# A change to a kernel

A Trainium2 kernel in raw Bass. Each change is traced through the code before it is run; then its result is given, and at the end why.

## The inputs

From the reference program:

~~~python
kernel_name = 'mk_macaron_d1_jaxref_r8_d13f30'
~~~

The reference program's inputs, by name, type and shape:

~~~text
L0_attn_inputs: float32 [4, 256, 512]
L0_attn_conv_w: float32 [3, 512, 384]
L0_attn_conv_b: float32 [384]
L0_attn_wq: float32 [128, 16, 64]
L0_attn_bq: float32 [16, 64]
L0_attn_wk: float32 [128, 16, 64]
L0_attn_bk: float32 [16, 64]
L0_attn_wv: float32 [128, 16, 64]
L0_attn_bv: float32 [16, 64]
L0_attn_wo: float32 [16, 64, 128]
L0_attn_bo: float32 [128]
L0_attn_proj_w: float32 [128, 512]
L0_attn_proj_b: float32 [512]
L0_ffn_w1: float32 [1792, 512]
L0_ffn_mean_w1: float32 [1792, 512]
L0_ffn_w2: float32 [512, 1792]
L0_ffn_mean_w2: float32 [512, 1792]
L0_ffn_w3: float32 [1792, 512]
L0_ffn_mean_w3: float32 [1792, 512]
~~~

## The kernel

This version passes the check below. Parts that the changes do not touch are left out, as marked.

~~~python
from contextlib import ExitStack
import concourse.bass as bass
from concourse import mybir
F32 = mybir.dt.float32
F32R = mybir.dt.float32r
I32 = mybir.dt.int32
I8 = mybir.dt.int8
ALU = mybir.AluOpType
ACT = mybir.ActivationFunctionType
AX_X = mybir.AxisListType.X
P = 128
BANK = 512
TOK = 1024
DM = 512
INTER = 1792
SEQS = 4
SEQ = TOK // SEQS
HALF = 512
KT = DM // P
NT = INTER // P
HT = HALF // P
W = 128
HEADS = 16
DH = 64
HD = HEADS * DH
BLK = 128
TAPS = 3
NEG = -1e30
EPS = 1e-5
RSQRT_MAGIC = float(0x5F3759DF)
RING = 4
CH1 = NT // 2
DIFF_DVE = (5, 6)
PREFETCH = 4
SCALE = DH ** -0.5
CONV_OUT = 3 * W
AW = TAPS * KT * CONV_OUT // BANK + 2 * HD // BANK
ST = SEQ // P
MT = HD // P
GH = 8
UNITS = ST * HEADS // GH
B_CONV, B_Q, B_K, B_V, B_O = 0, 3, 3 + MT, 3 + 2 * MT, 3 + 3 * MT
F_X, F_C, F_Q, F_K, F_V, FRONT = 0, 2, 5, 9, 13, 14
def at_least(eng, sem, value):
    if not (isinstance(value, int) and value <= 0):
        eng.wait_ge(sem, value)
def macaron(nc, x_in, w_in, base_in, attw_in, bias_in, projb_in, scratch, out):
    with ExitStack() as ctx:
        def at(name, shape, offset, dt=F32):
            return nc.alloc_sbuf_tensor_at(name, [P] + shape, dt, offset=offset)
        def sem(name):
            return ctx.enter_context(nc.semaphore(name))
        COMMON = 640
        x = at("x", [TOK // P, DM], COMMON)
        o = COMMON + 4 * TOK // P * DM
        ident = at("ident", [P], o)
        ones = at("ones", [P], o + 512)
        stats = at("stats", [HT, 6], o + 1024)
        newton = at("newton", [HT], o + 1120)
        varep = at("varep", [HT], o + 1152)
        mv = at("mv", [2 * HT, 2], o + 1184)
        rstd = at("rstd", [2 * HT], o + 1504)
        abs_sum = at("abs_sum", [3, NT], o + 1248)
        abs_tot = at("abs_tot", [3], o + 1440)
        coeff = at("coeff", [3], o + 1472)
        ident_r = at("ident_r", [P], o + 1536, F32R)
        mask_r = at("mask_r", [4, BLK], o + 2048, F32R)
        projb = at("projb", [DM], o + 4096)
        bias = at("bias", [B_O + 1], o + 6144)
        o = COMMON + 22656
        w13_h = at("w13_h", [2, 2, 512], o, F32R)
        w13_l = at("w13_l", [2, 2, 512], o + 8192, F32R)
        w2_h = at("w2_h", [2, DM], o + 16384, F32R)
        w2_l = at("w2_l", [2, DM], o + 20480, F32R)
        hid = at("hid", [2, HALF], o + 24576)
        hid_h = at("hid_h", [2, HALF], o + 28672, F32R)
        hid_l = at("hid_l", [2, HALF], o + 32768, F32R)
        xT_h = at("xT_h", [KT, HALF], o + 36864, F32R)
        xT_l = at("xT_l", [KT, HALF], o + 45056, F32R)
        WTS = o + 53248
        wts = at("wts", [3, NT, 512], WTS)
        R3 = WTS + 4 * NT * 3 * 512
        sgn = at("sgn", [3, NT, 512], R3, I8)
        gates = at("gates", [NT, HALF], R3 + 21504)
        raw = at("raw", [RING, 1024], R3 + 50176)
        xn = [at("xn_a", [HT, DM], R3 + 21504), at("xn_b", [HT, DM], R3 + 57344)]
        mask_f = at("mask_f", [4, BLK], R3 + 21504 + 4 * 512 * (NT - 1))
        aw_h = at("aw_h", [AW, BANK], R3, F32R)
        aw_l = at("aw_l", [AW, BANK], R3 + 26624, F32R)
        aw_raw = at("aw_raw", [2, BANK], R3 + 53248)
        a = COMMON + 22656
        probs = at("probs", [2, GH * BLK], a)
        pT_h = at("pT_h", [2, 4 * BLK], a + 8192, F32R)
        pT_l = at("pT_l", [2, 4 * BLK], a + 12288, F32R)
        pw_h = at("pw_h", [DM], a + 16384, F32R)
        pw_l = at("pw_l", [DM], a + 18432, F32R)
        qT_h = at("qT_h", [MT, SEQ], a + 20480, F32R)
        qT_l = at("qT_l", [MT, SEQ], a + 28672, F32R)
        kT_h = at("kT_h", [MT, SEQ], a + 36864, F32R)
        kT_l = at("kT_l", [MT, SEQ], a + 45056, F32R)
        a, b, c = (WTS + (m * NT + PREFETCH) * 2048 for m in range(3))
        xp_h = at("xp_h", [KT, SEQ + 2], a, F32R)
        xp_l = at("xp_l", [KT, SEQ + 2], a + 4128, F32R)
        mraw = [at("mraw_0", [2, BANK], R3 + 61440), at("mraw_1", [2, BANK], a + 8256)]
        cT_h = at("cT_h", [2, SEQ], a + 12352, F32R)
        cT_l = at("cT_l", [2, SEQ], a + 14400, F32R)
        cv = at("cv", [SEQ], a + 16448)
        vt_h = at("vt_h", [ST, W], a + 17472, F32R)
        vt_l = at("vt_l", [ST, W], a + 18496, F32R)
        m_h = at("m_h", [HEADS, W], b, F32R)
        m_l = at("m_l", [HEADS, W], b + 8192, F32R)
        yT_h = at("yT_h", [SEQ], b + 16384, F32R)
        yT_l = at("yT_l", [SEQ], b + 17408, F32R)
        row_max = at("row_max", [2, GH], b + 18432)
        neg_max = at("neg_max", [2, GH], b + 18496)
        row_sum = at("row_sum", [2, GH], b + 18560)
        inv_sum = at("inv_sum", [2, GH], b + 18624)
        out_bias = at("out_bias", [1], b + 18688)
        zT_h = at("zT_h", [2, 4, ST, BLK], c, F32R)
        zT_l = at("zT_l", [2, 4, ST, BLK], c + 8192, F32R)
        xs = at("xs", [ST, DM], R3 + 57344)
        def columns(part, first, n):
            return part[:, :, :].rearrange("p c n -> p (c n)")[:, first:first + n]
        def conv_w(part, tap, k, m):
            return columns(part, (tap * KT + k) * CONV_OUT + m * W, W)
        K_COL = TAPS * KT * CONV_OUT
        Q_COL = K_COL + HD
        bank = [ctx.enter_context(nc.psum_tensor(f"bank{i}", [P, BANK], F32)) for i in range(8)]
        ps_gate, ps_up, acc = bank[0:2], bank[2:4], bank[4:8]
        ps_xT = bank[0:4]
        ps_total = bank[4]
        ps_front, ps_y, ps_turn, ps_score = bank[0:3], bank[3], bank[4:6], bank[6:8]
        ps_m = [bank[2], bank[3], bank[2], bank[3]]
        x_loaded = [sem("x_loaded_a"), sem("x_loaded_b")]
        raw_loaded = [sem(f"raw_loaded{i}") for i in range(RING)]
        diff_done = sem("diff_done")
        dve_diff = sem("dve_diff")
        sign_done = sem("sign_done")
        abs_done = sem("abs_done")
        tot_ready = sem("tot_ready")
        tot_sum = sem("tot_sum")
        const_ready = sem("const_ready")
        dve_chain = sem("dve_chain")
        xn_ready = sem("xn_ready")
        xT_done = sem("xT_done")
        xT_hi = sem("xT_hi")
        xT_lo = sem("xT_lo")
        w1_formed = sem("w1_formed")
        w3_formed = sem("w3_formed")
# ... lines 150 to 181 left out
        front_done = sem("front_done")
        front_hi = sem("front_hi")
        front_lo = sem("front_lo")
        score_done = sem("score_done")
        max_found = sem("max_found")
# ... lines 187 to 201 left out
        def chunk_slot(k):
            return k % RING, k // RING + 1
        def pool_diffs(k):
            return k + 1 - sum(1 for c in DIFF_DVE if c < k)
        def ring_steps(eng, body):
            for t in range(4):
                body(t, t, 0)
            with eng.Fori(0, (NT - 6) // 4) as j:
                for q in range(4):
                    body(j * 4 + (4 + q), 4 + q, j)
            for t in range(NT - 2, NT):
                body(t, t, 0)
        def tile_of(m, i):
            return wts[:, m, bass.ds(i, 1), :].rearrange("p a n -> p (a n)")
        def small_chunk(m, tt, j):
            k = CH1 + (m - 1) * NT + tt
            return k % RING, j + (k // RING + 1)
        def before(m):
            return CH1 + (m - 1) * NT
        def split_of(f):
            return f + 1 if f < F_C + 2 else f
# ... lines 223 to 225 left out
            def load_chunk1(k):
                at_least(sp, abs_done, k - RING + 1)
                at_least(sp, sign_done, k - RING + 1)
                slot, _ = chunk_slot(k)
                sp.dma_start(raw[:, slot, :], w_in[:, 1024 * k:1024 * (k + 1)]).then_inc(raw_loaded[slot], 16)
                sp.dma_start(wts[:, 0, 2 * k:2 * k + 2, :].rearrange("p t n -> p (t n)"),
                             base_in[:, 1024 * k:1024 * (k + 1)]).then_inc(raw_loaded[slot], 16)
            def load_small_chunk(m, t, tt, j):
                if m == 1:
                    at_least(sp, abs_done, t + (before(m) - RING + 1))
                at_least(sp, sign_done, t + (before(m) - RING + 1))
                slot, _ = small_chunk(m, tt, j)
                cols = bass.ds(t * 512 + m * NT * 512, 512)
                sp.dma_start(raw[:, slot, 0:512], w_in[:, cols]).then_inc(raw_loaded[slot], 16)
                sp.dma_start(tile_of(m, t), base_in[:, cols]).then_inc(raw_loaded[slot], 16)
            def load_attw_chunk(c, slot):
                at_least(sp, aw_hi, c - 1)
                at_least(sp, aw_lo, c - 1)
                sp.dma_start(aw_raw[:, slot, :], attw_in[:, bass.ds(c * BANK, BANK)]).then_inc(aw_loaded[slot], 16)
            def load_attw(c0, c1, first):
                if first:
                    sp.wait_ge(sign_done, before(3))
                for c in range(c0, c0 + 2):
                    load_attw_chunk(c, c % 2)
                with sp.Fori(1, (c1 - c0) // 2) as j:
                    for q in range(2):
                        load_attw_chunk(j * 2 + (c0 + q), (c0 + q) % 2)
                if (c1 - c0) % 2:
                    load_attw_chunk(c1 - 1, (c1 - 1) % 2)
            def load_formed(i, slot, j):
                at_least(sp, w_loaded[slot], j * 16)
                sp.dma_start(wts[:, :, bass.ds(i, 1), :].rearrange("p a b n -> p a (b n)"),
                             scratch[:, bass.ds(i * 1536, 1536)].rearrange("p (a n) -> p a n", a=3)
                             ).then_inc(w_loaded[slot], 16)
# ... lines 260 to 291 left out
        def _(pool):
# ... lines 293 to 307 left out
            def small_diff(m, t, tt, j):
                slot, use = small_chunk(m, tt, j)
                pool.wait_ge(raw_loaded[slot], use * 32)
                pool.tensor_tensor(raw[:, slot, 0:512], raw[:, slot, 0:512], tile_of(m, t),
                                   ALU.subtract).then_inc(diff_done, 1)
            for m in (1, 2):
                ring_steps(pool, lambda t, tt, j: small_diff(m, t, tt, j))
            pool.wait_ge(small_loaded, 32)
            with pool.Fori(0, SEQS) as s:
                pool.wait_ge(xs_ready, s + 1)
                for t in range(ST):
# ... lines 319 to 321 left out
        def _(act):
            def sign1(k):
                if k in DIFF_DVE:
                    act.wait_ge(dve_diff, DIFF_DVE.index(k) + 1)
                else:
                    act.wait_ge(diff_done, pool_diffs(k))
                slot, _ = chunk_slot(k)
                act.activation(sgn[:, 0, 2 * k:2 * k + 2, :],
                               raw[:, slot, :].rearrange("p (t n) -> p t n", t=2), ACT.Sign).then_inc(sign_done, 1)
            def small_sign(m, t, tt, j):
                act.wait_ge(diff_done, t + (before(m) - len(DIFF_DVE) + 1))
                r = raw[:, small_chunk(m, tt, j)[0], 0:512]
                ins = act.activation(sgn[:, m, bass.ds(t, 1), :].rearrange("p a n -> p (a n)"), r, ACT.Sign)
                if m == 2:
                    ins = act.activation(r, r, ACT.Abs, accum_out=abs_sum[:, 2, bass.ds(t, 1)])
                ins.then_inc(sign_done, 1)
            def xT_high(p, first=0, last=KT):
                for k in range(first, last):
                    act.wait_ge(xT_done, KT * p + k + 1)
                    act.activation(xT_h[:, k, :], ps_xT[k][:, :], ACT.Copy).then_inc(xT_hi, 1)
            def early_high(m, t, tt):
                n = m * NT + tt
                act.wait_ge((w1_formed, w3_formed)[m], t + 1)
                at_least(act, early_done, t + (m * NT - 3))
                act.activation(w13_h[:, n % 2, n // 2 % 2, :], tile_of(m, t), ACT.Copy).then_inc(w13_hi, 1)
            def silu_store(t, tt):
                act.wait_ge(early_done, t + 1)
                act.activation(gates[:, bass.ds(t, 1), :].rearrange("p a n -> p (a n)"), bank[tt % 4][:, :],
                               ACT.Silu).then_inc(silu_done, 1)
            def w13_high(i, base, b):
                at_least(act, up_done, i + (base - NT - 1))
                act.activation(w13_h[:, b, :, :], wts[:, 0:2, bass.ds(i, 1), :].rearrange("p a b n -> p a (b n)"),
                               ACT.Copy).then_inc(w13_hi, 1)
            def w2_high(i, base, b, first):
                if first:
                    act.wait_ge(w2_formed, i + 1)
                at_least(act, down_done, i + (base - 1))
                act.activation(w2_h[:, b, :], tile_of(2, i), ACT.Copy).then_inc(w2_hi, 1)
            def hid_high(i, base, b, first):
                act.wait_ge(hid_ready, i + (base + 1))
                at_least(act, down_done, i + (base - 1))
                src = gates[:, bass.ds(i, 1), :].rearrange("p a n -> p (a n)") if first else hid[:, b, :]
                act.activation(hid_h[:, b, :], src, ACT.Copy).then_inc(hid_hi, 1)
            def silu(i, base, b):
                act.wait_ge(gate_done, i + (base - NT + 1))
                at_least(act, hid_lo, i + (base - 1))
                act.activation(hid[:, b, :], ps_gate[b][:, :], ACT.Silu).then_inc(silu_done, 1)
            def attw_high(c, slot, use):
                act.wait_ge(aw_loaded[slot], use * 16)
                act.activation(aw_h[:, bass.ds(c, 1), :].rearrange("p a n -> p (a n)"), aw_raw[:, slot, :],
                               ACT.Copy).then_inc(aw_hi, 1)
# ... lines 373 to 394 left out
            def next_half(p):
                w2_high(0, NT * p, 0, False)
                xT_high(p)
                w13_high(1, NT * p, 1)
# ... lines 399 to 406 left out
            def gate_step(t, tt, j):
                early_high(0, t, tt)
                small_sign(1, t, tt, j)
                if tt >= 2:
                    silu_store(t - 2, tt - 2)
            def up_step(t, tt, j):
                early_high(1, t, tt)
                if isinstance(t, int) and t < 2:
                    silu_store(NT - 2 + t, NT - 2 + t)
                small_sign(2, t, tt, j)
            ring_steps(act, gate_step)
            ring_steps(act, up_step)
            def down_step(i, b):
                hid_high(i, 0, b, True)
                w2_high(i, 0, b, True)
# ... lines 422 to 431 left out
            def high(out, in_, bias_column=None):
                if bias_column is None:
                    return act.activation(out, in_, ACT.Copy)
                return act.activation(out, in_, ACT.Identity, bias=bias_column)
            def front(n, f):
                act.wait_ge(front_done, n * FRONT + (f + 1))
                src = ps_front[f % 3]
                if f < F_C:
                    ins = high(xp_h[:, 2 * f:2 * f + 2, 1:SEQ + 1], src[:, :].rearrange("p (k n) -> p k n", k=2))
                elif f < F_Q:
                    m = f - F_C
                    ins = high(cT_h[:, m, :], src[:, 0:SEQ], bias[:, B_CONV + m:B_CONV + m + 1])
                elif f < F_V:
                    part, col = (qT_h, B_Q) if f < F_K else (kT_h, B_K)
                    for e in range(2):
                        m = (f - F_Q) % 4 * 2 + e
                        ins = high(part[:, m, :], src[:, e * SEQ:(e + 1) * SEQ], bias[:, col + m:col + m + 1])
                else:
                    ins = high(vt_h[:, :, :].rearrange("p b n -> p (b n)"), src[:, 0:SEQ])
                ins.then_inc(front_hi, 1)
# ... lines 452 to 461 left out
            def probs_high(s, u):
                for e in range(2):
                    act.wait_ge(turn_done, s * 2 * UNITS + (2 * u + e + 1))
                    high(pT_h[:, e, :], ps_turn[e][:, :]).then_inc(turn_hi, 1)
            def z_high(s, u):
                for e in range(2):
                    act.wait_ge(z_done, s * 2 * UNITS + (2 * u + e + 1))
                    high(zT_h[:, e, :, u % ST, :], ps_turn[e][:, :].rearrange("p (k n) -> p k n", k=4)).then_inc(z_hi, 1)
            def y_high(s):
                act.wait_ge(y_done, s + 1)
                high(yT_h[:, :], ps_y[:, 0:SEQ], out_bias[:, :]).then_inc(y_hi, 1)
            def attend(s, n, after):
                def fronts(first, last):
                    if n is not None:
                        for f in range(first, last):
                            front(n, f)
# ... lines 478 to 496 left out
                z_high(s, 3)
                fronts(F_K + 3, F_V)
                y_high(s)
                fronts(F_V, FRONT)
                if after is not None:
                    for f in range(F_X, F_C):
                        front(after, f)
            act.wait_ge(w_saved, 16 * NT)
            act.wait_ge(w2_lo, 2 * NT)
            act.wait_ge(small_loaded, 32)
            for f in range(F_X, F_C):
                front(0, f)
            for q in range(4):
                act.wait_ge(m_done, q + 1)
                high(m_h[:, 4 * q:4 * q + 4, :].rearrange("p a n -> p (a n)"), ps_m[q][:, :]).then_inc(m_hi, 1)
            act.wait_ge(down_done, 2 * NT)
            act.wait_ge(aw_loaded[AW % 2], 16 * (AW // 2 + 1))
            high(pw_h[:, :], aw_raw[:, AW % 2, :]).then_inc(aw_hi, 1)
            for f in range(F_C, FRONT):
                if f != F_C + 2:
                    front(0, f)
            for f in range(F_X, F_C):
                front(1, f)
            act.wait_ge(bias_ready, 1)
            with act.Fori(0, SEQS - 2) as s:
                attend(s, s + 1, s + 2)
            attend(SEQS - 2, SEQS - 1, None)
            attend(SEQS - 1, None, None)
            act.wait_ge(w_loaded[0], 16)
            w13_high(0, 2 * NT, 0)
            xT_high(2, KT - 1)
            act.wait_ge(x_attended, 2 * HT)
            w2_high(0, 2 * NT, 0, False)
            act.wait_ge(w_loaded[1], 16)
            w13_high(1, 2 * NT, 1)
            passes(2, True)
            passes(3, False)
        @block.vector
        def _(dve):
            chain = [0]
            def link(ins):
                chain[0] += 1
                ins.then_inc(dve_chain, 1)
                dve.wait_ge(dve_chain, chain[0])
            def norm_sums(p):
                for t in range(HT):
                    last = dve.bn_stats(stats[:, t, :], x[:, HT * p + t, :])
                link(last)
            def norm_stats(p):
                half = slice(HT * p, HT * (p + 1))
                v, r, w = varep[:, :], rstd[:, half], newton[:, :]
                dve.memset(v, EPS)
                for t in range(HT):
                    last = dve.bn_aggr(mv[:, HT * p + t, :], stats[:, t, :])
                link(last)
                link(dve.tensor_tensor(v, mv[:, half, 1], v, ALU.add))
                link(dve.tensor_scalar(r.bitcast(I32), v.bitcast(I32), -0.5, RSQRT_MAGIC, ALU.mult, ALU.add))
                for _ in range(3):
                    link(dve.scalar_tensor_tensor(out=w, in0=r, scalar=-0.5, in1=r, op0=ALU.mult, op1=ALU.mult))
                    link(dve.tensor_tensor(w, w, v, ALU.mult))
                    link(dve.scalar_tensor_tensor(out=r, in0=w, scalar=1.5, in1=r, op0=ALU.add, op1=ALU.mult))
            def normalise(p, first=0, last=HT):
                for t in range(first, last):
                    i = HT * p + t
                    ins = dve.tensor_scalar(xn[p][:, t, :], x[:, i, :], mv[:, i, 0:1], rstd[:, i:i + 1],
                                            ALU.subtract, ALU.mult)
                if last == HT:
                    ins.then_inc(xn_ready, 1)
            def xT_low(p, first=0, last=KT):
                for k in range(first, last):
                    dve.wait_ge(xT_hi, KT * p + k + 1)
                    dve.tensor_tensor(xT_l[:, k, :], ps_xT[k][:, :], xT_h[:, k, :].bitcast(F32),
                                      ALU.subtract).then_inc(xT_lo, 1)
            def sum_abs1(k):
                slot, use = chunk_slot(k)
                if k in DIFF_DVE:
                    dve.wait_ge(raw_loaded[slot], 32 * use)
                    r = raw[:, slot, :].rearrange("p (t n) -> p t n", t=2)
                    dve.tensor_tensor(r, r, wts[:, 0, 2 * k:2 * k + 2, :], ALU.subtract).then_inc(dve_diff, 1)
                    dve.wait_ge(dve_diff, DIFF_DVE.index(k) + 1)
                else:
                    dve.wait_ge(diff_done, pool_diffs(k))
                dve.tensor_reduce(abs_sum[:, 0, k:k + 1], raw[:, slot, :], AX_X, ALU.add,
                                  apply_absolute_value=True).then_inc(abs_done, 1)
            def small_sum(t, tt, j):
                dve.wait_ge(diff_done, t + (before(1) - len(DIFF_DVE) + 1))
                dve.tensor_reduce(abs_sum[:, 1, bass.ds(t, 1)], raw[:, small_chunk(1, tt, j)[0], 0:512],
                                  AX_X, ALU.add, apply_absolute_value=True).then_inc(abs_done, 1)
            def form(m, i, done):
                dve.scalar_tensor_tensor(out=tile_of(m, i), in0=sgn[:, m, bass.ds(i, 1), :].rearrange("p a n -> p (a n)"),
                                         scalar=coeff[:, m:m + 1], in1=tile_of(m, i), op0=ALU.mult,
                                         op1=ALU.add).then_inc(done, 1)
            def early_low(m, t, tt):
                n = m * NT + tt
                dve.wait_ge(w13_hi, t + (m * NT + 1))
                at_least(dve, early_done, t + (m * NT - 3))
                dve.tensor_tensor(w13_l[:, n % 2, n // 2 % 2, :], tile_of(m, t),
                                  w13_h[:, n % 2, n // 2 % 2, :].bitcast(F32), ALU.subtract).then_inc(w13_lo, 1)
            def w13_low(i, base, b):
                dve.wait_ge(w13_hi, i + (base + NT + 1))
                dve.tensor_tensor(w13_l[:, b, :, :], wts[:, 0:2, bass.ds(i, 1), :].rearrange("p a b n -> p a (b n)"),
                                  w13_h[:, b, :, :].bitcast(F32), ALU.subtract).then_inc(w13_lo, 1)
            def w2_low(i, base, b):
                dve.wait_ge(w2_hi, i + (base + 1))
                dve.tensor_tensor(w2_l[:, b, :], tile_of(2, i),
                                  w2_h[:, b, :].bitcast(F32), ALU.subtract).then_inc(w2_lo, 1)
            def hidden_early(t, tt):
                dve.wait_ge(silu_done, t + 1)
                dve.wait_ge(early_done, t + (NT + 1))
                h = gates[:, bass.ds(t, 1), :].rearrange("p a n -> p (a n)")
                dve.tensor_tensor(h, h, bank[(NT + tt) % 4][:, :], ALU.mult).then_inc(hid_ready, 1)
            def hidden_early_low(i, b):
                dve.wait_ge(hid_hi, i + 1)
                dve.tensor_tensor(hid_l[:, b, :], gates[:, bass.ds(i, 1), :].rearrange("p a n -> p (a n)"),
                                  hid_h[:, b, :].bitcast(F32), ALU.subtract).then_inc(hid_lo, 1)
            def hidden(i, base, b):
                dve.wait_ge(silu_done, i + (base + 1))
                dve.wait_ge(up_done, i + (base - NT + 1))
                h = hid[:, b, :]
                dve.tensor_tensor(h, h, ps_up[b][:, :], ALU.mult).then_inc(hid_ready, 1)
                dve.wait_ge(hid_hi, i + (base + 1))
                dve.tensor_tensor(hid_l[:, b, :], h, hid_h[:, b, :].bitcast(F32), ALU.subtract).then_inc(hid_lo, 1)
            def attw_low(c, slot):
                dve.wait_ge(aw_hi, c + 1)
                high, low = (v[:, bass.ds(c, 1), :].rearrange("p a n -> p (a n)") for v in (aw_h, aw_l))
                dve.tensor_tensor(low, aw_raw[:, slot, :], high.bitcast(F32), ALU.subtract).then_inc(aw_lo, 1)
            def low(out, in_, high, bias_column=None):
                if bias_column is None:
                    return dve.tensor_tensor(out, in_, high.bitcast(F32), ALU.subtract)
                return dve.scalar_tensor_tensor(out=out, in0=in_, scalar=bias_column, in1=high.bitcast(F32),
                                                op0=ALU.add, op1=ALU.subtract)
            def sequence_norm(n):
                for t in range(ST):
                    i = bass.ds(n * ST + t, 1)
                    ins = dve.tensor_scalar(xs[:, t, :], x[:, i, :].rearrange("p a n -> p (a n)"),
                                            mv[:, i, 0:1].rearrange("p a n -> p (a n)"), rstd[:, i],
                                            ALU.subtract, ALU.mult)
                ins.then_inc(xs_ready, 1)
            def front(n, f):
                if f == F_C + 2:
                    dve.wait_ge(front_done, n * FRONT + (f + 1))
                else:
                    dve.wait_ge(front_hi, n * (FRONT - 1) + split_of(f))
                src = ps_front[f % 3]
                if f < F_C:
                    ins = low(xp_l[:, 2 * f:2 * f + 2, 1:SEQ + 1], src[:, :].rearrange("p (k n) -> p k n", k=2),
                              xp_h[:, 2 * f:2 * f + 2, 1:SEQ + 1])
                elif f < F_C + 2:
                    m = f - F_C
                    ins = low(cT_l[:, m, :], src[:, 0:SEQ], cT_h[:, m, :], bias[:, B_CONV + m:B_CONV + m + 1])
                elif f == F_C + 2:
                    ins = dve.tensor_scalar(cv[:, :], src[:, 0:SEQ], bias[:, B_CONV + 2:B_CONV + 3], None, ALU.add)
                elif f < F_V:
                    hi, lo, col = (qT_h, qT_l, B_Q) if f < F_K else (kT_h, kT_l, B_K)
                    for e in range(2):
                        m = (f - F_Q) % 4 * 2 + e
                        ins = low(lo[:, m, :], src[:, e * SEQ:(e + 1) * SEQ], hi[:, m, :], bias[:, col + m:col + m + 1])
                else:
                    ins = low(vt_l[:, :, :].rearrange("p b n -> p (b n)"), src[:, 0:SEQ],
                              vt_h[:, :, :].rearrange("p b n -> p (b n)"))
                ins.then_inc(front_lo, 1)
            def maxima(s, u):
                for e in range(2):
                    dve.wait_ge(score_done, s * 2 * UNITS + (2 * u + e + 1))
                    ins = dve.tensor_reduce(row_max[:, u % 2, 4 * e:4 * e + 4],
                                            ps_score[e][:, :].rearrange("p (k n) -> p k n", k=4), AX_X, ALU.max)
                ins.then_inc(max_found, 1)
                dve.wait_ge(max_found, s * UNITS + (u + 1))
                dve.tensor_scalar(neg_max[:, u % 2, :], row_max[:, u % 2, :], -SCALE, None,
                                  ALU.mult).then_inc(max_ready, 1)
            def probabilities(s, u):
                dve.wait_ge(exp_done, s * 2 * UNITS + (2 * u + 2))
                dve.reciprocal(inv_sum[:, u % 2, :], row_sum[:, u % 2, :]).then_inc(sum_inverted, 1)
                dve.wait_ge(sum_inverted, s * UNITS + (u + 1))
                p = probs[:, u % 2, :].rearrange("p (h n) -> p h n", h=GH)
                dve.tensor_tensor(p, p, inv_sum[:, u % 2, :].unsqueeze(2).broadcast_to([P, GH, BLK]),
                                  ALU.mult).then_inc(norm_done, 1)
            def probs_low(s, u):
                for e in range(2):
                    dve.wait_ge(turn_hi, s * 2 * UNITS + (2 * u + e + 1))
                    low(pT_l[:, e, :], ps_turn[e][:, :], pT_h[:, e, :]).then_inc(turn_lo, 1)
            def z_low(s, u):
                for e in range(2):
                    dve.wait_ge(z_hi, s * 2 * UNITS + (2 * u + e + 1))
                    low(zT_l[:, e, :, u % ST, :], ps_turn[e][:, :].rearrange("p (k n) -> p k n", k=4),
                        zT_h[:, e, :, u % ST, :]).then_inc(z_lo, 1)
            def y_low(s):
                dve.wait_ge(y_hi, s + 1)
                low(yT_l[:, :], ps_y[:, 0:SEQ], yT_h[:, :], out_bias[:, :]).then_inc(y_lo, 1)
            def output(s):
                dve.wait_ge(x_biased, s * ST + ST)
                for b in range(ST):
                    dve.wait_ge(out_done, s * ST + (b + 1))
                    tile = x[:, bass.ds(s * ST + b, 1), :].rearrange("p a n -> p (a n)")
                    dve.tensor_tensor(tile, ps_turn[b][:, :], tile, ALU.add).then_inc(x_attended, 1)
            def attend(s, n, after):
                def fronts(first, last):
                    if n is not None:
                        for f in range(first, last):
                            front(n, f)
                probabilities(s, 0)
                norm_ahead = n is not None and after is None
                if norm_ahead:
                    dve.wait_ge(x_attended, HT)
                    norm_sums(0)
                fronts(F_C, F_C + 1)
                maxima(s, 1)
                probs_low(s, 0)
                if norm_ahead:
                    norm_stats(0)
                probabilities(s, 1)
                fronts(F_C + 1, F_C + 2)
                z_low(s, 0)
                maxima(s, 2)
                probs_low(s, 1)
                fronts(F_C + 2, F_Q)
                probabilities(s, 2)
                z_low(s, 1)
                fronts(F_Q, F_Q + 1)
                maxima(s, 3)
                fronts(F_Q + 1, F_Q + 2)
                probs_low(s, 2)
                probabilities(s, 3)
                fronts(F_Q + 2, F_Q + 3)
                z_low(s, 2)
                fronts(F_Q + 3, F_K + 1)
                probs_low(s, 3)
                if n is None:
                    xT_low(2, 0, KT - 1)
                fronts(F_K + 1, F_K + 3)
                z_low(s, 3)
                fronts(F_K + 3, F_V)
                if after is not None:
                    sequence_norm(after)
                y_low(s)
                fronts(F_V, FRONT)
                if n is not None:
                    maxima(n, 0)
                if after is not None:
                    for f in range(F_X, F_C):
                        front(after, f)
                if norm_ahead:
                    normalise(0)
                if n is None:
                    w13_low(0, 2 * NT, 0)
                    xT_low(2, KT - 1)
                output(s)
            def first_front():
                dve.wait_ge(w_saved, 16 * NT)
                for part in (xp_h, xp_l):
                    for column in (0, SEQ + 1):
                        dve.memset(part[:, :, column:column + 1].bitcast(F32), 0.0)
                for f in range(F_X, F_C):
                    front(0, f)
                for q in range(4):
                    dve.wait_ge(m_hi, q + 1)
                    high, low_part = (v[:, 4 * q:4 * q + 4, :].rearrange("p a n -> p (a n)") for v in (m_h, m_l))
                    low(low_part, ps_m[q][:, :], high).then_inc(m_lo, 1)
            def step(i, base, b, split=True):
                if base == NT:
                    attw_low(i - 1, 1 - b)
                if split:
                    w13_low(i, base, b)
                hidden(i - 1, base, 1 - b)
                w2_low(i, base, b)
            def passes(p, carry_on):
                base = NT * p
                if p == 1:
                    dve.wait_ge(x_updated, HT)
                    norm_sums(0)
                step(1, base, 1, False)
                if p == 2:
                    norm_sums(1)
                with dve.Fori(1, NT // 2) as j:
                    step(j * 2, base, 0)
                    step(j * 2 + 1, base, 1)
                if p == 1:
                    norm_stats(0)
                    sequence_norm(0)
                if p == 2:
                    norm_stats(1)
                    normalise(1)
                if carry_on:
                    w13_low(0, base + NT, 0)
                hidden(NT - 1, base, 1)
                if carry_on:
                    next_half(p + 1)
                if p == 1:
                    first_front()
                update_x(p)
            def next_half(p):
                w2_low(0, NT * p, 0)
                xT_low(p)
                w13_low(1, NT * p, 1)
            def update_x(p):
                for t in range(HT):
                    if t == HT - 1:
                        dve.wait_ge(down_done, NT * (p + 1))
                    else:
                        dve.wait_ge(down_tile, (HT - 1) * p + t + 1)
                    tile = x[:, HT * p % (2 * HT) + t, :]
                    dve.scalar_tensor_tensor(out=tile, in0=acc[t][:, :], scalar=0.5, in1=tile, op0=ALU.mult,
                                             op1=ALU.add).then_inc(x_updated, 1)
            def total(m, n):
                dve.tensor_reduce(abs_tot[:, m:m + 1], abs_sum[:, m, 0:n], AX_X, ALU.add).then_inc(tot_ready, 1)
            def mean(m):
                dve.wait_ge(tot_sum, m + 1)
                link(dve.tensor_scalar(coeff[:, m:m + 1], ps_total[:, m:m + 1], 1.0 / (INTER * DM), None, ALU.mult))
            dve.wait_ge(x_loaded[0], 16)
            norm_sums(0)
            norm_stats(0)
            normalise(0)
            for k in range(CH1):
                sum_abs1(k)
                if k == 2:
                    xT_low(0)
            dve.wait_ge(abs_done, CH1)
            total(0, CH1)
            mean(0)
            dve.wait_ge(sign_done, CH1)
            def gate_step(t, tt, j):
                if tt + 1 < NT:
                    form(0, t + 1, w1_formed)
                early_low(0, t, tt)
                small_sum(t, tt, j)
                if isinstance(t, int) and t == 3:
                    dve.wait_ge(x_loaded[1], 16)
                    norm_sums(1)
            form(0, 0, w1_formed)
            ring_steps(dve, gate_step)
            dve.wait_ge(abs_done, before(2))
            total(1, NT)
            mean(1)
            dve.wait_ge(sign_done, before(2))
            def up_step(t, tt, j):
                if tt + 1 < NT:
                    form(1, t + 1, w3_formed)
                early_low(1, t, tt)
                if tt == NT - 1:
                    dve.wait_ge(sign_done, before(3))
                    total(2, NT)
                if tt >= 2:
                    hidden_early(t - 2, tt - 2)
                if isinstance(t, int) and t == 3:
                    norm_stats(1)
            form(1, 0, w3_formed)
            ring_steps(dve, up_step)
            mean(2)
            hidden_early(NT - 2, NT - 2)
            def down_step(i, b):
                form(2, i, w2_formed)
                hidden_early_low(i, b)
                w2_low(i, 0, b)
            down_step(0, 0)
            hidden_early(NT - 1, NT - 1)
            down_step(1, 1)
            normalise(1, 0, HT // 2)
            with dve.Fori(1, NT // 2) as j:
                down_step(j * 2, 0)
                down_step(j * 2 + 1, 1)
            normalise(1, HT // 2, HT)
            w13_low(0, NT, 0)
            next_half(1)
            update_x(0)
            passes(1, False)
            dve.wait_ge(aw_hi, AW + 1)
            low(pw_l[:, :], aw_raw[:, AW % 2, :], pw_h[:, :]).then_inc(aw_lo, 1)
            dve.wait_ge(small_loaded, 32)
            front(0, F_C)
            dve.wait_ge(x_updated, 2 * HT)
            sequence_norm(1)
            norm_sums(1)
            norm_stats(1)
            front(0, F_C + 1)
            dve.wait_ge(bias_sum, 1)
            dve.tensor_tensor(out_bias[:, :], ps_turn[0][:, 0:1], bias[:, B_O:B_O + 1], ALU.add).then_inc(bias_ready, 1)
            for f in range(F_C + 2, FRONT):
                front(0, f)
            for f in range(F_X, F_C):
                front(1, f)
            maxima(0, 0)
            with dve.Fori(0, SEQS - 2) as s:
                attend(s, s + 1, s + 2)
            attend(SEQS - 2, SEQS - 1, None)
            attend(SEQS - 1, None, None)
            w2_low(0, 2 * NT, 0)
            w13_low(1, 2 * NT, 1)
            passes(2, True)
            passes(3, False)
        @block.tensor
        def _(pe):
            def product3(out, lhs, rhs, start, stop):
                pe.matmul(out, lhs[0], rhs[0], start=start, stop=False)
                pe.matmul(out, lhs[0], rhs[1], start=False, stop=False)
                return pe.matmul(out, lhs[1], rhs[0], start=False, stop=stop)
            def transpose_x(p):
                pe.wait_ge(xn_ready, p + 1)
                if p % 2:
                    pe.wait_ge(silu_done, NT * p)
                    pe.wait_ge(hid_ready, NT * p)
                turn_x(p, 0, KT)
            def turn_x(p, first, last_k):
                for k in range(first, last_k):
                    for t in range(HT):
                        last = pe.transpose(ps_xT[k][:, t * P:(t + 1) * P], xn[p % 2][:, t, k * P:(k + 1) * P],
                                            ident[:, :])
                    last.then_inc(xT_done, 1)
            def width_product(out, b, m):
                for k in range(KT):
                    last = product3(out, [w[:, b, m, k * P:(k + 1) * P] for w in (w13_h, w13_l)],
                                    [v[:, k, :] for v in (xT_h, xT_l)], k == 0, k == KT - 1)
                return last
            def early_product(m, t, tt):
                n = m * NT + tt
                pe.wait_ge(w13_lo, t + (m * NT + 1))
                if m and tt >= 4:
                    pe.wait_ge(hid_ready, t - 3)
                else:
                    at_least(pe, silu_done, t + (m * NT - 3))
                if isinstance(t, int) and t == NT - 2:
                    sum_total(m + 1)
                out = bank[n % 4][:, :]
                for k in range(KT):
                    last = product3(out, [w[:, n % 2, n // 2 % 2, k * P:(k + 1) * P] for w in (w13_h, w13_l)],
                                    [v[:, k, :] for v in (xT_h, xT_l)], k == 0, k == KT - 1)
                last.then_inc(early_done, 1)
            def sum_total(m):
                pe.wait_ge(tot_ready, m + 1)
                pe.matmul(ps_total[:, m:m + 1], ones[:, :], abs_tot[:, m:m + 1],
                          start=True, stop=True).then_inc(tot_sum, 1)
            def gate_up(i, base, b):
                pe.wait_ge(w13_lo, i + (base + NT + 1))
                at_least(pe, silu_done, i + (base - 1))
                width_product(ps_gate[b][:, :], b, 0).then_inc(gate_done, 1)
                at_least(pe, hid_ready, i + (base - 1))
                width_product(ps_up[b][:, :], b, 1).then_inc(up_done, 1)
            def down(i, base, b, start, stop):
                pe.wait_ge(w2_lo, i + (base + 1))
                pe.wait_ge(hid_lo, i + (base + 1))
                if start:
                    at_least(pe, x_updated, HT * (base // NT))
                for t in range(HT):
                    ins = product3(acc[t][:, :], [h[:, b, t * P:(t + 1) * P] for h in (hid_h, hid_l)],
                                    [w[:, b, :] for w in (w2_h, w2_l)], start, stop)
                    if t == HT - 1:
                        ins.then_inc(down_done, 1)
                    elif stop:
                        ins.then_inc(down_tile, 1)
            def passes(p, carry_on):
                base = NT * p
                pe.wait_ge(xT_lo, KT * (p + 1))
                gate_up(0, base, 0)
                gate_up(1, base, 1)
                down(0, base, 0, True, False)
                with pe.Fori(1, NT // 2) as j:
                    gate_up(j * 2, base, 0)
                    down(j * 2 - 1, base, 1, False, False)
                    gate_up(j * 2 + 1, base, 1)
                    down(j * 2, base, 0, False, False)
                if carry_on:
                    transpose_x(p + 1)
                if p == 1:
                    first_front()
                down(NT - 1, base, 1, False, True)
            def front_bank(n, f):
                before = f - 3 if f >= 3 else -1 - (FRONT - 1 - f) % 3
                at_least(pe, front_lo, n * FRONT + (before + 1))
                return ps_front[f % 3]
            def turn_tokens(n):
                pe.wait_ge(xs_ready, n + 1)
                for f in range(F_X, F_C):
                    dst = front_bank(n, f)
                    for k in range(2):
                        for b in range(ST):
                            last = pe.transpose(dst[:, (k * ST + b) * P:(k * ST + b + 1) * P],
                                                xs[:, b, (2 * f + k) * P:(2 * f + k + 1) * P], ident[:, :])
                    last.then_inc(front_done, 1)
            def conv(n, m, first=0, last=KT):
                dst = front_bank(n, F_C + m) if first == 0 else ps_front[(F_C + m) % 3]
                for k in range(first, last):
                    if m == 0:
                        pe.wait_ge(front_lo, n * FRONT + (F_X + k // 2 + 1))
                    for tap in range(TAPS):
                        ins = product3(dst[:, 0:SEQ], [conv_w(w, tap, k, m) for w in (aw_h, aw_l)],
                                       [v[:, k, tap:tap + SEQ] for v in (xp_h, xp_l)],
                                       k == 0 and tap == 0, k == KT - 1 and tap == TAPS - 1)
                if last == KT:
                    ins.then_inc(front_done, 1)
            def heads_of(n, f):
                c, col = (0, Q_COL) if f < F_K else (1, K_COL)
                pe.wait_ge(front_lo, n * FRONT + (F_C + c + 1))
                dst = front_bank(n, f)
                for e in range(2):
                    m = (f - F_Q) % 4 * 2 + e
                    last = product3(dst[:, e * SEQ:(e + 1) * SEQ], [columns(w, col + m * P, P) for w in (aw_h, aw_l)],
                                    [v[:, c, :] for v in (cT_h, cT_l)], True, True)
                last.then_inc(front_done, 1)
            def turn_values(n):
                pe.wait_ge(front_lo, n * FRONT + (F_C + 3))
                dst = front_bank(n, F_V)
                for b in range(ST):
                    last = pe.transpose(dst[:, b * BLK:(b + 1) * BLK], cv[:, b * BLK:(b + 1) * BLK], ident[:, :])
                last.then_inc(front_done, 1)
            def scores(s, u, parities=(0, 1)):
                g, b = u // ST, u % ST
                pe.wait_ge(front_lo, s * FRONT + (F_K + 2 * g + 2))
                for e in parities:
                    rows, dst = slice(e * DH, (e + 1) * DH), ps_score[e]
                    at_least(pe, exp_done, s * 2 * UNITS + (2 * u + e - 1))
                    pe.matmul(dst[:, :], ident_r[:, :], mask_r[:, :, :].rearrange("p a n -> p (a n)"),
                              start=True, stop=False)
                    for k in range(4):
                        last = product3(dst[:, k * BLK:(k + 1) * BLK],
                                        [v[rows, 4 * g + k, b * BLK:(b + 1) * BLK] for v in (qT_h, qT_l)],
                                        [v[rows, 4 * g + k, b * BLK:(b + 1) * BLK] for v in (kT_h, kT_l)],
                                        False, k == 3)
                    last.then_inc(score_done, 1)
            def turn_probs(s, u):
                pe.wait_ge(norm_done, s * UNITS + (u + 1))
                for e in range(2):
                    if u:
                        pe.wait_ge(z_lo, s * 2 * UNITS + (2 * u + e - 1))
                    for k in range(4):
                        last = pe.transpose(ps_turn[e][:, k * BLK:(k + 1) * BLK],
                                            probs[:, u % 2, (4 * e + k) * BLK:(4 * e + k + 1) * BLK], ident[:, :])
                    last.then_inc(turn_done, 1)
            def attended(s, u):
                if u == 0:
                    pe.wait_ge(front_lo, s * FRONT + FRONT)
                for e in range(2):
                    pe.wait_ge(turn_lo, s * 2 * UNITS + (2 * u + e + 1))
                    product3(ps_turn[e][:, :], [v[:, u % ST, :] for v in (vt_h, vt_l)],
                             [v[:, e, :] for v in (pT_h, pT_l)], True, True).then_inc(z_done, 1)
            def group_output(s, g):
                for e in range(2):
                    pe.wait_ge(z_lo, s * 2 * UNITS + (4 * g + 3 + e))
                    for k in range(4):
                        h = GH * g + 4 * e + k
                        last = product3(ps_y[:, 0:SEQ], [v[:, h, :] for v in (m_h, m_l)],
                                        [v[:, e, k, :, :].rearrange("p b n -> p (b n)") for v in (zT_h, zT_l)],
                                        h == 0, h == HEADS - 1)
                if g:
                    last.then_inc(y_done, 1)
            def project(s):
                pe.wait_ge(y_lo, s + 1)
                for b in range(ST):
                    product3(ps_turn[b][:, :], [v[:, b * BLK:(b + 1) * BLK] for v in (yT_h, yT_l)],
                             [v[:, :] for v in (pw_h, pw_l)], True, True).then_inc(out_done, 1)
            def attend(s, n, after):
                ahead = n is not None
                if ahead:
                    conv(n, 0)
                else:
                    pe.wait_ge(xn_ready, 3)
                    turn_x(2, 0, 2)
                scores(s, 1)
                turn_probs(s, 0)
                if ahead:
                    conv(n, 1)
                attended(s, 0)
                if ahead:
                    conv(n, 2, 0, KT // 2)
                scores(s, 2)
                turn_probs(s, 1)
                if ahead:
                    conv(n, 2, KT // 2, KT)
                attended(s, 1)
                if ahead:
                    heads_of(n, F_Q)
                scores(s, 3)
                if ahead:
                    heads_of(n, F_Q + 1)
                turn_probs(s, 2)
                group_output(s, 0)
                attended(s, 2)
                if ahead:
                    for f in range(F_Q + 2, F_K + 2):
                        heads_of(n, f)
                if not ahead:
                    turn_x(2, 2, KT - 1)
                turn_probs(s, 3)
                if ahead:
                    heads_of(n, F_K + 2)
                attended(s, 3)
                if ahead:
                    heads_of(n, F_K + 3)
                if ahead:
                    scores(n, 0, (0,))
                group_output(s, 1)
                if ahead:
                    turn_values(n)
                    scores(n, 0, (1,))
                if after is not None:
                    turn_tokens(after)
                if not ahead:
                    pe.wait_ge(y_lo, s + 1)
                    turn_x(2, KT - 1, KT)
                project(s)
            def first_front():
                pe.wait_ge(silu_done, 2 * NT)
                turn_tokens(0)
                pe.wait_ge(hid_ready, 2 * NT)
                for q in range(4):
                    g, e = q // 2, q % 2
                    rows = slice(e * DH, (e + 1) * DH)
                    pe.wait_ge(mraw_loaded[g], 16)
                    at_least(pe, m_lo, q - 1)
                    for k in range(4):
                        cols = slice(k * W, (k + 1) * W)
                        last = pe.matmul(ps_m[q][:, cols], mraw[g][rows, 0, cols], mraw[g][rows, 1, cols],
                                         start=True, stop=True)
                    last.then_inc(m_done, 1)
            pe.wait_ge(const_ready, 3)
            transpose_x(0)
            sum_total(0)
            pe.wait_ge(xT_lo, KT)
            for m in range(2):
                ring_steps(pe, lambda t, tt, j: early_product(m, t, tt))
# ... lines 1115 to 1139 left out
            scores(0, 0, (1,))
            with pe.Fori(0, SEQS - 2) as s:
                attend(s, s + 1, s + 2)
            attend(SEQS - 2, SEQS - 1, None)
            attend(SEQS - 1, None, None)
            passes(2, True)
            passes(3, False)
def kernel(**inputs):
# ... lines 1148 to 1151 left out
    def inner_cols(w):
        return w.reshape(NT, P, KT, P).transpose(3, 0, 2, 1).reshape(P, NT, DM)
    def inner_rows(w):
        return w.reshape(DM, NT, P).transpose(2, 1, 0)
    def columns(v):
        return v.reshape(-1, P).T
# ... lines 1158 to 1162 left out
    arrays = {
        "x": a["attn_inputs"].reshape(TOK, DM),
        "w": _np.concatenate([inner_cols(a["ffn_w1"]), inner_cols(a["ffn_w3"]), inner_rows(a["ffn_w2"])],
                             axis=1).reshape(P, 3 * NT * DM),
        "base": _np.concatenate([inner_cols(a["ffn_mean_w1"]), inner_cols(a["ffn_mean_w3"]),
                                 inner_rows(a["ffn_mean_w2"])], axis=1).reshape(P, 3 * NT * DM),
        "attw": _np.concatenate([v.reshape(P, -1) for v in attw], axis=1),
        "bias": _np.concatenate(biases, axis=1),
# ... lines 1171 to 1174 left out
    args = [nc.dram_tensor(n, v.shape, F32, kind="ExternalInput").ap() for n, v in arrays.items()]
    scratch = nc.dram_tensor("formed_weights", (P, NT * 3 * DM), F32, kind="Internal").ap()
    out = nc.dram_tensor("out", (TOK, DM), F32, kind="ExternalOutput").ap()
    macaron(nc, *args, scratch, out)
    r = _run(nc, [arrays], core_ids=[0])
    return r.results[0]["out"].reshape(SEQS, SEQ, DM)
~~~

## The check

Each version is built for the chip and then run in the instruction-level simulator with its race detector on. The run must end, and the outputs must be finite and agree with the reference within bounds. A version can fail by a data race, a semaphore race, a deadlock, NaN or inf, wrong values, a read of memory that it has not written, or a refusal by the build. The simulator fills memory that was never written with NaN and refuses most reads of bytes that still belong to an earlier tile.

## Change 1, to the kernel above

~~~diff
--- before.py
+++ after.py
@@ -83,7 +83,8 @@
         sgn = at("sgn", [3, NT, 512], R3, I8)
         gates = at("gates", [NT, HALF], R3 + 21504)
         raw = at("raw", [RING, 1024], R3 + 50176)
-        xn = [at("xn_a", [HT, DM], R3 + 21504), at("xn_b", [HT, DM], R3 + 57344)]
+        xn = [at(f"xn_{p}", [HT, DM], R3 + place)
+              for p, place in enumerate((21504, 57344, 57344, 21504))]
         mask_f = at("mask_f", [4, BLK], R3 + 21504 + 4 * 512 * (NT - 1))
         aw_h = at("aw_h", [AW, BANK], R3, F32R)
         aw_l = at("aw_l", [AW, BANK], R3 + 26624, F32R)
@@ -557,7 +558,7 @@
                     link(dve.scalar_tensor_tensor(out=r, in0=w, scalar=1.5, in1=r, op0=ALU.add, op1=ALU.mult))
             def normalise(p, first=0, last=HT):
                 for t in range(first, last):
-                    i = HT * p + t
+                    i = HT * p % (2 * HT) + t
                     ins = dve.tensor_scalar(xn[p][:, t, :], x[:, i, :], mv[:, i, 0:1], rstd[:, i:i + 1],
                                             ALU.subtract, ALU.mult)
                 if last == HT:
@@ -716,6 +717,8 @@
                 maxima(s, 3)
                 fronts(F_Q + 1, F_Q + 2)
                 probs_low(s, 2)
+                if norm_ahead:
+                    normalise(2)
                 probabilities(s, 3)
                 fronts(F_Q + 2, F_Q + 3)
                 z_low(s, 2)
@@ -735,8 +738,6 @@
                 if after is not None:
                     for f in range(F_X, F_C):
                         front(after, f)
-                if norm_ahead:
-                    normalise(0)
                 if n is None:
                     w13_low(0, 2 * NT, 0)
                     xT_low(2, KT - 1)
@@ -775,7 +776,7 @@
                     sequence_norm(0)
                 if p == 2:
                     norm_stats(1)
-                    normalise(1)
+                    normalise(3)
                 if carry_on:
                     w13_low(0, base + NT, 0)
                 hidden(NT - 1, base, 1)
@@ -898,7 +899,7 @@
             def turn_x(p, first, last_k):
                 for k in range(first, last_k):
                     for t in range(HT):
-                        last = pe.transpose(ps_xT[k][:, t * P:(t + 1) * P], xn[p % 2][:, t, k * P:(k + 1) * P],
+                        last = pe.transpose(ps_xT[k][:, t * P:(t + 1) * P], xn[p][:, t, k * P:(k + 1) * P],
                                             ident[:, :])
                     last.then_inc(xT_done, 1)
             def width_product(out, b, m):
~~~

### Trace

1. Hunks in order.
- `xn` becomes four tensors of 8192 bytes: xn_0 at R3+21504, xn_1 and xn_2 at R3+57344, xn_3 at R3+21504.
- `normalise` takes its x/mv/rstd index modulo 2*HT = 8.
- DVE `attend`: `normalise(2)` is added after `probs_low(s, 2)`, under `norm_ahead`.
- DVE `attend`: `normalise(0)` is removed after the fronts.
- DVE `passes`, p == 2: `normalise(1)` becomes `normalise(3)`.
- PE `turn_x` reads `xn[p]` instead of `xn[p % 2]`.

2. Indices. `HT * p % (2 * HT) + t` gives 0..3 for p=0, 4..7 for p=1, 0..3 for p=2, 4..7 for p=3. `mv` and `rstd` have 8 entries and x has 8 tiles, so all are in range. The split calls `normalise(1, 0, HT // 2)` and `normalise(1, HT // 2, HT)` give tiles 4,5 and 6,7 as before. PE calls are `transpose_x(0)`, p=2 in attend's `turn_x(2, ...)`, and `transpose_x(p + 1)` = 3 in passes(2, True). The p=1 call is not in a printed line; its writer is xn[1], at the old xn_b address. Each reader finds its own writer: xn[2] by normalise(2), xn[3] by normalise(3).

3. Semaphore `xn_ready`. Increments arise only when `last == HT`: 1 after normalise(0), 2 after the second half of normalise(1), 3 after normalise(2), 4 after normalise(3). PE waits `xn_ready, 3` in the final attend, and p + 1 = 4 in transpose_x(3). The increment sits on the last DVE instruction; the Trainium skill's PSUM page states that the VectorE queue is strict FIFO, and its VectorE page says that the next operation is held until the pipe drains. The first three tiles are therefore covered by the fourth's increment. Values are unchanged; only the time of 3 moves.

4. Does normalise(2) overwrite live bytes? It writes R3+57344..65536. Overlapping tensors: `xn_1` (57344..65536), `xs` (57344..61440), `mraw_0` (61440..65536), `raw` (50176..66560). `aw_raw` is 53248..57344, ending exactly where xn_2 starts. AW = 3*4*384/512 + 2*1024/512 = 13, so aw_h is 0..26624 and aw_l 26624..53248: untouched, even though heads_of(3) still reads them.

5. xs: the last write is `sequence_norm(after)` with after=3, in the loop trip s=1. PE reads it in `turn_tokens(3)`, incrementing `front_done`. ACT `front(3, 0..1)` waits for that, and DVE `front(after, f)` waits `front_hi` in the same trip. Thus DVE has passed the last xs read before attend(2, 3, None) starts. The call there has after=None, so no sequence_norm follows to damage xn_2.

6. mraw_0: its printed read by PE, in first_front, comes before `m_done`; ACT waits it, then DVE waits `m_hi`. That is closed long before attend. raw belongs to the weight chunks, all consumed by the sign and sum waits `sign_done, before(3)`. No printed later writer hits 57344..65536 before turn_x(2, KT - 1, KT).

7. Are the inputs of normalise(2) ready? In attend(2), `dve.wait_ge(x_attended, HT)` precedes `norm_sums(0)`, and `norm_stats(0)` follows after probs_low(s, 0); both end in `link`, which waits for completion. normalise(2) comes two probability steps later. It reads x tiles 0..3; output(2) later writes tiles 4,5. Pool's printed lines wait `xs_ready`, and its body is left out, but DVE `output` for s=0,1 waited `x_biased` up to 4 before writing those tiles.

8. Does the move create a cycle? normalise(2) contains no wait, so it only delays `probabilities(s, 3)`. The removed call also carried no wait. The old place protected xn_a from heads_of reads of aw; at the new address there is nothing of that kind to protect.

9. normalise(3) writes R3+21504..29696, covering the tail of aw_h and the head of aw_l. Could PE still read them? The last reader is sequence 3's conv and heads_of, in attend(2). DVE `fronts(..., FRONT)` for n=3 waits for `front_hi`, which follows `front_done`. In passes(2) DVE is also behind `up_done`, later on PE. The gates tensor shares those bytes but is the first half's buffer; later passes use `hid`. transpose_x(3) waits for value 4.

10. Allocation: names xn_0..xn_3 are new and distinct among those printed, and same-address tensors already exist as xn_b and xs. The farthest end is still raw's 66560, so no space grows. Operands keep F32, shape and engine; `tensor_scalar` takes the same [P,1] scalars.

11. Forecast: a pass. The riskiest access is normalise(2) over the former xs bytes, ordered by DVE's `front_hi` wait in trip s=1; the second is normalise(3) over aw, ordered by the front waits for sequence 3. Nothing found fails; left-out SP and Pool lines remain the small doubt.

Verdict before the run: it passes the check (chance of passing: 93 in 100).

### Result

The version failed with a data race.

~~~text
PsumBankConflict: PSUM bank conflict (core 0): PE WRITE(bank1) and the earlier Activation READ(bank1) both use PSUM bank 1, partitions 0-31, and nothing orders them: the earlier instruction is Activation instruction #434 and engine PE is only synchronized with Activation instructions through #433.
Prior Instruction I-1482 : ACT Activation wait:S[front_done]>=56 out=[dt.float32r@vt_h_101_set:[[256, 128], [1, 256]]] in=[dt.float32@bank1_set:[[512, 128], [1, 256]], 0, 1, 0] func=ActivationFunctionType.Copy  update:S[front_hi]++1
Current Instruction I-5107 :  PE Matmult out=[dt.float32@bank1_set:[[512, 128], [1, 128]]] in=[dt.float32@ident_50_set:[[128, 128], [1, 128]], dt.float32@xn_2_79_set+128:[[2048, 128], [1, 128]]] start_tensor_calc=True stop_tensor_calc=True is_transpose=True tile_size=(128, 128) tile_position=(0, 0) 
~~~

## Trying a fix

The current instruction is PE's transpose of xn_2 into bank1, the k = 1 part of `turn_x(2, 0, 2)` in `attend(SEQS - 1, None, None)`. The prior one is ACT's `front(3, F_V)`: 3 * 14 + 14 = 56, and 13 % 3 = 1. The old `normalise(0)` followed `fronts(F_V, FRONT)`, so `xn_ready` 3 also meant that bank1 had been read. Moving it up as `normalise(2)` removed that order. PE's wait for `y_lo` in `project(2)` covers the fronts through F_K + 3 and ACT's `y_high`, but not front F_V, which comes after them. The `front_lo` wait in `attended(3, 0)` is too late. PE must wait for `front_lo` 56 before the transposes. DVE raises it after its own bank1 read, which follows ACT's, so one wait covers both readers and `normalise(2)` stays early.

~~~diff
--- before.py
+++ after.py
@@ -1050,4 +1050,5 @@
                 else:
                     pe.wait_ge(xn_ready, 3)
+                    pe.wait_ge(front_lo, s * FRONT + FRONT)
                     turn_x(2, 0, 2)
                 scores(s, 1)
~~~

With s = 3 the wait is for 56, the total of four sequences of 14 increments. The last comes from DVE's front F_V in `attend(2, 3, None)`, which needs only PE's earlier `turn_values(3)`, so no cycle arises. Bank 0 is covered as well; bank 3 keeps its `y_lo` wait. No space or count changes. A second fault hidden in the left-out ACT lines or in the reused xn_2 bytes is the remaining small risk. Chance of passing: 93 in 100.

The patched version passed the check.

The run confirms that the `front_lo` wait for 56 orders the bank 1 writes after their readers; the patched version was not run on a chip. The patch cures the fault, and `normalise(2)` keeps its early place. It also keeps bank 0's transposes from overlapping sequence 3's last front, though they need not wait for it; for bank 1 that overlap was the fault. The printed code shows no other place to mend.

## Why change 1 failed

The deciding rule is the message's: a PE write to a PSUM bank must be ordered after another engine's earlier read of the same bank on the same 32-partition quadrant, whichever name the bank goes by. Before the change, `pe.wait_ge(xn_ready, 3)` gave that order, since DVE raised the value after its last front. On a chip PE could overwrite values not yet read, and the Trainium skill's PSUM page says a TensorE write against a reader on one bank and quadrant raises PSUM_COLLISION (not run).

The trace in hindsight. Step 8 went wrong in "it only delays `probabilities(s, 3)`": the moved call also raises `xn_ready` to 3 earlier. "The removed call also carried no wait" is true of the call itself, and "there is nothing of that kind to protect" is true of the SBUF bytes, but step 8 treated the old place as protecting SBUF bytes only. Step 3 noticed "only the time of 3 moves" but never asked what PE does after waiting for 3. Step 11 was wrong to call `normalise(2)` over the former xs bytes the riskiest access: the transposes into bank 1 were.

No step visited PSUM, although `ps_xT = bank[0:4]` and `ps_front` as `bank[0:3]` are both printed. The patched version adds the order for bank 1. Bank 0's last front, f = 12, needed nothing: DVE reads it before `y_low`, whose `y_lo` increment `project` waits for.

Step 3 also leaned on the DRAIN as ordering. The Trainium skill's VectorE page says that the DRAIN is not a data-visibility fence. The step's conclusion is not what failed: the kernel before the change relies on the same single increment after four tiles, and it passes.

To carry over. When a semaphore increment moves earlier in an engine's program, list the waits it used to stand behind, and check every buffer that the waiting engine touches next, PSUM banks under other names included.
